# A change to a kernel

A Trainium2 kernel in raw Bass. Each change is traced through the code before it is run; then its result is given, and at the end why.

## The inputs

From the reference program:

~~~python
kernel_name = 'mk_vit_tower_d1_tok_img768_r4_cad461'
~~~

The reference program's inputs, by name, type and shape:

~~~text
x: float32 [64, 3, 96, 96]
L0_tok_ln1_g: float32 [768]
L0_tok_ln1_b: float32 [768]
L0_tok_W_lin: float32 [768, 192]
L0_tok_b_lin: float32 [192]
L0_tok_ln2_g: float32 [192]
L0_tok_ln2_b: float32 [192]
L0_tok_pos_embedding: float32 [1, 37, 192]
L0_tok_cls_token: float32 [1, 1, 192]
L0_attn_Wq: float32 [192, 512]
L0_attn_Wk: float32 [192, 512]
L0_attn_Wv: float32 [192, 768]
L0_attn_Wrk: float32 [32, 512]
L0_attn_r_w_bias: float32 [8, 64]
L0_attn_r_r_bias: float32 [8, 64]
L0_attn_Wo: float32 [768, 192]
L0_attn_bo: float32 [192]
L0_ffn_Wg: float32 [192, 8]
L0_ffn_W1: float32 [8, 192, 768]
L0_ffn_b1: float32 [8, 768]
L0_ffn_W2: float32 [8, 768, 192]
L0_ffn_b2: float32 [8, 192]
~~~

## The kernel

This version passes the check below. Parts that the changes do not touch are left out, as marked.

~~~python
from contextlib import ExitStack
import numpy as np
import concourse.bass as bass
from concourse import mybir
F32 = mybir.dt.float32
BF16 = mybir.dt.bfloat16
F32R = mybir.dt.float32r
I32 = mybir.dt.int32
ALU = mybir.AluOpType
ACT = mybir.ActivationFunctionType
AX = mybir.AxisListType
B, C, IMG, PATCH = 64, 3, 96, 16
NH = IMG // PATCH
D = 192
T = NH * NH + 1
H, K, V, F = 8, 64, 96, 32
R = 2 * T - 1
E, HID = 8, 4 * D
CAP = int(1.25 * B * T * 2 / E)
EPS = 1e-5
IPG = 3
G = IPG * T
NG = -(-B // IPG)
STEPS = NG // 2
ROWS = NG * G
LAST = B * T - (NG - 1) * G
G2 = 2 * G
KD = D // 2
HB = H // 2
WIDE = 640
SKEW = WIDE - 1
REL_IMG = T * SKEW
SPLIT = 96
PD = C * PATCH * PATCH
PC = PD // 128
XF = NH * PD
TAIL = 4
XW = D + TAIL
NT = -(-CAP // 128)
HALF = CAP // 2
HC = HID // 128
NQKV = 2 * H * K + H * V
HIGH_BY_DVE = (1, 3)
N_EARLY, N_CONST, N_QKV, N_AW = 5, 18, 12, 7
UNITS = NH * NH // 2
NF = NH // 2
N_FILL = 2
BY_ACT = ((10, 14), (14, NG))
ND = 10
RANKED = [0, 1, 5, 6, 2, 3, 7, 4, 8, 9, 10]
SLOTS_AFTER = {2: 0, 4: 1, 5: 2, 6: 3, 7: 4, 8: 5, 9: 6}
OWN_BEFORE = {0: (0, 4), 4: (10, 14), 5: (4, 10), 8: (14, NG)}
HALF_ULP = 2.0 ** -25
BIG = 1.0e6
assert NG % 2 == 0 and 36 * WIDE + H * R <= REL_IMG
BLOCKS = ((0, 0), (0, 1), (0, 2), (1, 0), (1, 1))
def head_at(j):
    return j % HB * 2 + j // HB
def is_step(s, n):
    return isinstance(s, int) and s == n
def tile_rows(i):
    return min(128, CAP - 128 * i)
def build(nc, x, ln1_g, ln1_b, W_lin, b_lin, ln2_g, ln2_b, pos_embedding, cls_token,
          Wq, Wk, Wv, Wrk, r_w_bias, r_r_bias, Wo, bo, Wg, W1, b1, W2, b2,
          c_ident, c_block, c_ind, c_pos, c_iota, c_upper, c_real, c_tok, c_blank, out):
    h_dram = nc.dram_tensor("h_tokens", [ROWS, D], F32).ap()
    rel_dram = nc.dram_tensor("rel_scores", [NG * IPG * REL_IMG + WIDE], F32).ap()
    xbuf = nc.dram_tensor("routed_rows", [E * CAP, XW], F32).ap()
    with ExitStack() as ctx:
        def sb(name, shape, dt=F32):
            return ctx.enter_context(nc.sbuf_tensor(name, shape, dt))
        phase = ctx.enter_context(ExitStack())
        def early(name, shape, dt=F32):
            return phase.enter_context(nc.sbuf_tensor(name, shape, dt))
        def sem(name):
            return ctx.enter_context(nc.semaphore(name))
        PS = ctx.enter_context(nc.psum_tensor("PS", [128, 8, 512], F32))
        ident = sb("ident", [128, 128])
        eidx = sb("eidx", [128, E])
        h_all = sb("h_all", [G, NG + 2, D])
        b1s = sb("b1s", [128, 2, HC])
        b2s = sb("b2s", [128, 2, D])
        first = sb("first", [128, 2, NT])
        wsel = sb("wsel", [128, 2, NT])
        wtmp = sb("wtmp", [128, 2, NT])
        dsti = sb("dsti", [128, 2, NT], I32)
        wh = early("wh", [128, 3, NQKV], F32R)
        wl = early("wl", [128, 2, NQKV], F32R)
        wide = early("wide", [128, (NH // 2) * XF])
        block = early("block", [G, G])
        ind = early("ind", [G, IPG])
        pos_f = early("pos_f", [F, R])
        iota8 = early("iota8", [G, 2, E])
        upper = early("upper", [G, G])
# ... lines 95 to 114 left out
        def carve(memory):
            at = [0]
            def piece(parts, n, dt=F32):
                words = n if dt is F32 else n // 2
                a, at[0] = at[0], at[0] + words
                assert at[0] <= memory.shape[1]
                v = memory[0:parts, a:a + words]
                return v if dt is F32 else v.bitcast(dt)
            return piece
# ... lines 124 to 139 left out
        RT = NG - 14
# ... lines 141 to 193 left out
        narrow = narrow_stage.enter_context(nc.sbuf_tensor("narrow", [128, 60 * D], F32))
# ... lines 195 to 205 left out
        before = [piece(G, ROWS, BF16).rearrange("p (i n) -> p i n", i=NG) for _ in range(2)]
        sgn[0] = piece(G, 4 * ROWS, BF16).rearrange("p (j i n) -> p j i n", j=4, i=NG)
        narrow_stage.close()
        woh = early("woh", [128, HC, D], F32R)
        wol = early("wol", [128, HC, D], F32R)
        oTh = early("oTh", [128, 2, HC * G], F32R)
        oTl = early("oTl", [128, 2, HC * G], F32R)
        phase.close()
        w1r = sb("w1r", [128, 3, HID])
        w2r = sb("w2r", [128, HC, D])
        xe = sb("xe", [128, 2, NT, XW])
        w1h = sb("w1h", [128, 3, HID], F32R)
        w1l = sb("w1l", [128, 2, HID], F32R)
        w2h = sb("w2h", [128, HC, D], F32R)
        w2l = sb("w2l", [128, HC, D], F32R)
        xeT = sb("xeT", [128, 3, CAP], F32R)
        hTh = sb("hTh", [128, HC, CAP], F32R)
        hTl = sb("hTl", [128, HC, CAP], F32R)
        hf = sb("hf", [128, 2, CAP])
        ye = sb("ye", [128, 2, NT, D])
        acc = sb("acc", [128, 2, NT, D])
        s_const = sem("const_loaded")
        s_early = sem("tok_weights_loaded")
        s_x = [[sem(f"x_loaded{j}_{f}") for f in range(2)] for j in range(NH // 2)]
        s_aw = sem("attn_weights_loaded")
        s_set = sem("memsets_done")
        s_setv = sem("dve_consts_done")
# ... lines 233 to 315 left out
        s_eb = [sem(f"expert_biases_loaded{p}") for p in range(2)]
# ... lines 317 to 320 left out
        s_w2h = sem("w2_high")
        s_w2l = sem("w2_low")
# ... lines 323 to 329 left out
        s_ye = sem("y_scaled")
        s_di = sem("dest_ready")
        s_zw = sem("w1_low_zeros")
# ... lines 333 to 336 left out
        def bc(ap, shape):
            return ap.to_broadcast(shape)
        def heads(bank, n):
            return PS[0:G, bank:bank + 2, :].rearrange("p a (h t) -> p (a h) t", h=HB)[:, :, 0:n]
        def hidden_bank(c):
            return 2 + 2 * (c % 3)
        def both_banks(bank):
            return PS[:, bank:bank + 2, :].rearrange("p a n -> p (a n)")[:, 0:CAP]
        blk = ctx.enter_context(nc.Block())
        @blk.sync
        def _(sp):
            def load_x(j):
                for f in range(2):
                    for u in range(2):
                        sp.dma_start(wide[64 * u:64 * u + 64, j * XF + f * (XF // 2):j * XF + (f + 1) * (XF // 2)],
                                     x[2 * j + u][:, f * (XF // 2):(f + 1) * (XF // 2)]).then_inc(s_x[j][f], 16)
# ... lines 353 to 367 left out
            sp.dma_start(blank[:, :], c_blank).then_inc(s_const, 16)
            sp.dma_start(g2B[:, :], bc(row(ln2_g), [128, D])).then_inc(s_const, 16)
            sp.dma_start(b2B[:, :], bc(row(ln2_b), [128, D])).then_inc(s_const, 16)
            for n in range(NH):
                src = pos_embedding[0, 1 + n * NH:1 + (n + 1) * NH, :].rearrange("(a t) d -> a (t d)", a=1)
                sp.dma_start(posB[64 * (n % 2):64 * (n % 2) + 64, n // 2, :],
                             bc(src, [64, NH * D])).then_inc(s_const, 16)
            sp.dma_start(clsB[:, 0, :], bc(cls_token[0], [64, D])).then_inc(s_const, 16)
            sp.dma_start(clsB[:, 1, :], bc(pos_embedding[0, 0:1, :], [64, D])).then_inc(s_const, 16)
            load_x(2)
            sp.dma_start(wrk[:, :], Wrk).then_inc(s_aw, 16)
            sp.dma_start(rwb[:, :], r_w_bias).then_inc(s_aw, 16)
            sp.dma_start(rrb[:, :], r_r_bias).then_inc(s_aw, 16)
            sp.dma_start(wo[:, :, :], Wo.rearrange("(c p) d -> p c d", p=128)).then_inc(s_aw, 16)
            sp.dma_start(boB[:, :], bc(row(bo), [G, D])).then_inc(s_aw, 16)
            sp.dma_start(wg[:, :, :], Wg.rearrange("(k p) n -> p k n", k=2)).then_inc(s_aw, 16)
            sp.dma_start(tok[:, :], c_tok).then_inc(s_aw, 16)
# ... lines 385 to 387 left out
            sp.dma_start(xbuf[0:n0].rearrange("(p n) w -> p n w", p=128),
                         bc(blank[:, :].rearrange("p (a w) -> p a w", a=1), [128, n0 // 128, XW])).then_inc(s_fill, 16)
            sp.dma_start(xbuf[n0:E * CAP], blank[0:E * CAP - n0, :]).then_inc(s_fill, 16)
            hv = h_dram[0:B * T, :].rearrange("(b t) d -> b t d", t=T)
            for j in range(NH // 2):
# ... lines 393 to 402 left out
                if j == 0:
# ... lines 404 to 409 left out
                    for W in (Wq, Wk, Wv):
                        n = W.shape[1]
                        for p0, b_, r0, rows_ in ((0, 0, 0, 128), (0, 1, 0, 64), (64, 1, 128, 64), (0, 2, 64, 128)):
                            sp.dma_start(wraw[p0:p0 + rows_, b_, at:at + n], W[r0:r0 + rows_]).then_inc(s_qkv, 16)
                        at += n
            for j in range(NH // 2):
# ... lines 416 to 421 left out
            def rows_of(start, n, pitch):
                return rel_dram[bass.ds(start, n * pitch)].rearrange("(p w) -> p w", w=pitch)[:, 0:H * R]
# ... lines 424 to 443 left out
            def load_w1(e):
                w = W1[bass.ds(e, 1)]
                half = w.rearrange("a (c p) n -> p (a c) n", p=64)
                sp.dma_start(w1r[:, 0, :], w.rearrange("a d n -> d (a n)")[0:128]).then_inc(s_w1r, 16)
                sp.dma_start(w1r[0:64, 1, :], half[:, 0, :]).then_inc(s_w1r, 16)
                sp.dma_start(w1r[64:128, 1, :], half[:, 2, :]).then_inc(s_w1r, 16)
                sp.dma_start(w1r[:, 2, :], w.rearrange("a d n -> d (a n)")[64:192]).then_inc(s_w1r, 16)
            def load_w2(e):
                sp.dma_start(w2r[:, :, :], W2[bass.ds(e, 1)].rearrange("a (c p) d -> p (a c) d", p=128)
                             ).then_inc(s_w2r, 16)
            def load_biases(e, p):
                sp.dma_start(b1s[:, p], b1[bass.ds(e, 1)].rearrange("a p c -> p (a c)")).then_inc(s_eb[p], 16)
                sp.dma_start(b2s[:, p], bc(b2[bass.ds(e, 1)], [128, D])).then_inc(s_eb[p], 16)
            def load_rows(e, p):
                full = CAP // 128
                sp.dma_start(xe[:, p, 0:full],
                             xbuf[bass.ds(e * CAP, full * 128)].rearrange("(n q) w -> q n w", q=128)
                             ).then_inc(s_ex[p], 16)
                sp.dma_start(xe[0:CAP - full * 128, p, full],
                             xbuf[bass.ds(e * CAP + full * 128, CAP - full * 128)]).then_inc(s_ex[p], 16)
            for g in range(2):
                sp.wait_ge(s_h1[g], STEPS)
            og = out[0:(NG - 1) * G].rearrange("(g p) d -> p g d", p=G)
            for p0, p1 in ((0, SPLIT), (SPLIT, G)):
                sp.dma_start(og[p0:p1], h_all[p0:p1, 0:NG - 1]).then_inc(s_out, 16)
# ... lines 469 to 478 left out
            def load_next(e, p, more):
                sp.wait_ge(s_w1h, e)
                sp.wait_ge(s_w1l, e)
                load_w1(e)
                sp.wait_ge(s_w2h, e)
                sp.wait_ge(s_w2l, e)
                load_w2(e)
                if more:
                    sp.wait_ge(s_di, e)
                    sp.wait_ge(s_xep, e)
                    load_rows(e + 1, 1 - p)
                    sp.wait_ge(s_hg, e * HC)
                    sp.wait_ge(s_ye, e * NT)
                    load_biases(e + 1, 1 - p)
            load_next(1, 1, True)
            with sp.Fori(1, E // 2 - 1) as i:
                load_next(i * 2, 0, True)
                load_next(i * 2 + 1, 1, True)
            load_next(E - 2, 0, True)
            load_next(E - 1, 1, False)
            sp.wait_ge(s_fill, 16 * N_FILL)
            sp.wait_ge(s_ys, 16 * NT * E)
        @blk.tensor
        def _(pe):
            pe.wait_ge(s_early, 16 * N_EARLY)
# ... lines 504 to 509 left out
            def tok_transpose(u):
                j, w = units[u]
                if w % (NH // 2) == 0:
                    pe.wait_ge(s_x[j][w // (NH // 2)], 32)
                if u >= 2:
                    pe.wait_ge(s_tTa, u - 1)
                for c in range(PC):
                    last = pe.transpose(PS[:, 2 * (u % 2) + c // 3, 128 * (c % 3):128 * (c % 3) + 128],
                                        xv[:, j, w, 128 * c:128 * c + 128], ident[:, :])
                last.then_inc(s_tT, 1)
            def tok_product(u):
                pe.wait_ge(s_tTa, u + 1)
                if u == 3:
                    pe.wait_ge(s_cb, 1)
                if u >= 4:
                    pe.wait_ge(s_tze, u - 3)
                for c in range(PC):
                    last = pe.matmul(PS[:, 4 + u % 4, 0:D], xTt[:, u % 2, c, :], W_cen[:, c, :],
                                     start=(c == 0), stop=(c == PC - 1))
                last.then_inc(s_tz, 1)
            tok_transpose(0)
            for c in range(PC):
                pe.matmul(PS[:, 7, 0:D], bc(bb1[:, c:c + 1], [128, 128]), W_raw[:, c, :], start=(c == 0), stop=False)
            pe.matmul(PS[:, 7, 0:D], ones[0:1, :], blin[:, :], start=False, stop=True).then_inc(s_brow, 1)
            pe.wait_ge(s_wc, 1)
            for u in range(len(units)):
# ... lines 536 to 545 left out
            def rows_transposed(s):
                pe.wait_ge(s_xn, s + 1)
                if not is_step(s, 0):
                    pe.wait_ge(s_v[1], s)
                for g in range(2):
                    for k in range(2):
                        last = pe.transpose(PS[:, 2, k * G2 + g * G:k * G2 + (g + 1) * G],
                                            xn[:, g, k * 64:k * 64 + 128], ident[0:G, 0:G])
                last.then_inc(s_xTp, 1)
            def project(m2, w0, bank, done):
                for m in (2 * m2, 2 * m2 + 1):
                    for nth, (w, b_) in enumerate(BLOCKS):
                        lhsT = (wh, wl)[w][:, b_, w0 + m * 128:w0 + (m + 1) * 128]
                        last = pe.matmul(PS[:, bank, (m % 2) * G2:(m % 2 + 1) * G2], lhsT, xT[:, b_, :],
                                         start=(nth == 0 and m % 2 == 0), stop=(nth == len(BLOCKS) - 1),
                                         skip_group_check=True)
                last.then_inc(done, 1)
            def relative(g):
                for h in range(H):
                    q0 = 64 * (h % 2)
                    last = pe.matmul(PS[0:G, (6, 0)[g] + h % 2, (h // 2) * R:(h // 2 + 1) * R],
                                     qr[q0:q0 + 64, h // 2, g * G:(g + 1) * G], rk[q0:q0 + 64, h // 2, :],
                                     start=(h // 2 == 0), stop=True, skip_group_check=True)
                last.then_inc(s_rp[g], 1)
            def probs_transposed(g):
                for j in range(H):
                    last = pe.transpose(heads(4 - 2 * g, G)[:, j, :], pb[:, g, j * G:(j + 1) * G], ident[0:G, 0:G])
                last.then_inc(s_ptp[g], 1)
            def probs_values(g):
                for j in range(H):
                    h = head_at(j)
                    last = pe.matmul(heads(4 - 2 * g, V)[:, j, :],
                                     pT[:, g, j * G:(j + 1) * G], v_sb[:, g, h * V:(h + 1) * V],
                                     start=(j % HB == 0), stop=True, skip_group_check=True)
                last.then_inc(s_op[g], 1)
            def outputs_transposed(g):
                for c in range(HC):
                    last = pe.transpose(PS[:, (6, 4)[g] + c // 3, (c % 3) * G:(c % 3 + 1) * G],
                                        o_sb[:, g, c * 128:(c + 1) * 128], ident[0:G, 0:G])
                last.then_inc(s_otp[g], 1)
            def output_product(g):
                for c in range(HC):
                    at = slice(c * G, (c + 1) * G)
                    pe.matmul(PS[0:G, g, 0:D], oTh[:, g, at], woh[:, c, :], start=(c == 0), stop=False)
                    pe.matmul(PS[0:G, g, 0:D], oTh[:, g, at], wol[:, c, :], start=False, stop=False)
                    last = pe.matmul(PS[0:G, g, 0:D], oTl[:, g, at], woh[:, c, :], start=False, stop=(c == HC - 1))
                last.then_inc(s_wop[g], 1)
            def values(g):
                for n in range(2):
                    at = 2 * H * K + n * HB * V
                    for nth, (w, b_) in enumerate(BLOCKS):
                        last = pe.matmul(PS[0:G, 2 * g + n, 0:HB * V], xT[:, b_, g * G:(g + 1) * G],
                                         (wh, wl)[w][:, b_, at:at + HB * V],
                                         start=(nth == 0), stop=(nth == len(BLOCKS) - 1))
                last.then_inc(s_vp[g], 1)
            def content(g):
                for h in range(H):
                    q0 = 64 * (h % 2)
                    last = pe.matmul(heads(4 + 2 * g, G)[:, h % 2 * HB + h // 2, :],
                                     qw[q0:q0 + 64, h // 2, g * G:(g + 1) * G],
                                     kT[q0:q0 + 64, h // 2, g * G:(g + 1) * G],
                                     start=(h // 2 == 0), stop=True, skip_group_check=True)
                last.then_inc(s_sp[g], 1)
            def gate_rows(s):
                for g in range(2):
                    pe.wait_ge(s_xr[g], s + 1)
                    for k in range(2):
                        last = pe.transpose(PS[0:KD, 3, k * G2 + g * G:k * G2 + (g + 1) * G],
                                            xn2[:, g, k * KD:(k + 1) * KD], ident[0:G, 0:G])
                last.then_inc(s_xrp, 1)
            def gate(s):
                pe.wait_ge(s_xrT, s + 1)
                for g in range(2):
                    for k in range(2):
                        last = pe.matmul(PS[0:G, 3, g * E:(g + 1) * E], xnT[:, k, g * G:(g + 1) * G], wg[:, k, :],
                                         start=(g == 0 and k == 0), stop=(k == 1), skip_group_check=True)
                last.then_inc(s_lp, 1)
# ... lines 623 to 727 left out
            for nth, j in enumerate(2 * q + a for q in RANKED for a in range(2)):
# ... lines 729 to 732 left out
                else:
                    pe.wait_ge(s_sgn, lot[0] + 1)
                pe.wait_ge(s_own, [a <= j < b_ for a, b_ in OWN_BEFORE.values()].index(True) + 1)
                if nth % 2 == 0 and nth >= 4:
                    pe.wait_ge(s_slot, nth // 2 - 1)
# ... lines 738 to 749 left out
            def expert_rows(e, p, i2, e_before=None):
                pe.wait_ge(s_ex[p], i2 * 32 + 32)
                for k in range(2):
                    if k == 1 and e_before is not None:
                        pe.wait_ge(s_hg, e_before * HC + 4)
                    for i in range(NT):
                        n = tile_rows(i)
                        last = pe.transpose(PS[:, 2 * k + i // 4, 128 * (i % 4):128 * (i % 4) + n],
                                            xe[0:n, p, i, k * 64:k * 64 + 128], ident[0:n, 0:n])
                last.then_inc(s_xep, 1)
            def hidden(e, first):
                pe.wait_ge(s_xeh, e + 1)
                pe.wait_ge(s_xel, e + 1)
                pe.wait_ge(s_w1h, e + 1)
                pe.wait_ge(s_w1l, e + 1)
                if first:
                    pe.wait_ge(s_zw, 1)
                for c in range(HC):
                    if c == 1 and not first:
                        pe.wait_ge(s_ye, e * NT)
                    if c >= 3:
                        pe.wait_ge(s_hg, e * HC + c - 2)
                    w = slice(c * 128, (c + 1) * 128)
                    for n in range(2):
                        for nth, (hl, b_) in enumerate(BLOCKS):
                            last = pe.matmul(PS[:, hidden_bank(c) + n, 0:HALF], (w1h, w1l)[hl][:, b_, w],
                                             xeT[:, b_, n * HALF:(n + 1) * HALF],
                                             start=(nth == 0), stop=(nth == len(BLOCKS) - 1))
                    last.then_inc(s_hp, 1)
            def results(e):
                pe.wait_ge(s_w2h, e + 1)
                pe.wait_ge(s_w2l, e + 1)
                pe.wait_ge(s_hg, e * HC + HC - 1)
                pe.wait_ge(s_hl, e * HC + HC - 1)
                for i in range(NT):
                    bank = 4 + i % 4
                    n = tile_rows(i)
                    if i >= 4:
                        pe.wait_ge(s_ye, e * NT + i - 3)
                    for c in range(HC):
                        if i == 0 and c == HC - 1:
                            pe.wait_ge(s_hg, e * HC + HC)
                            pe.wait_ge(s_hl, e * HC + HC)
                        at = slice(128 * i, 128 * i + n)
                        pe.matmul(PS[0:n, bank, 0:D], hTh[:, c, at], w2h[:, c, :], start=(c == 0), stop=False)
                        pe.matmul(PS[0:n, bank, 0:D], hTh[:, c, at], w2l[:, c, :], start=False, stop=False)
                        last = pe.matmul(PS[0:n, bank, 0:D], hTl[:, c, at], w2h[:, c, :], start=False,
                                         stop=(c == HC - 1))
                    last.then_inc(s_yp, 1)
            expert_rows(0, 0, 0)
            hidden(0, True)
            expert_rows(1, 1, 0, 0)
            results(0)
            with pe.Fori(0, E // 2 - 1) as i:
                hidden(i * 2 + 1, False)
                expert_rows(i * 2 + 2, 0, i + 1, i * 2 + 1)
                results(i * 2 + 1)
                hidden(i * 2 + 2, False)
                expert_rows(i * 2 + 3, 1, i + 1, i * 2 + 2)
                results(i * 2 + 2)
# ... lines 810 to 812 left out
        def _(act):
# ... lines 814 to 819 left out
            def rows_transposed(s):
                act.wait_ge(s_xTp, s + 1)
                nc.scalar.copy(xT[:, 0:2, :].rearrange("p k n -> p (k n)"), PS[:, 2, 0:2 * G2]).then_inc(s_xTh, 1)
            def queries(s, q, bias, done):
                for m in range(HB):
                    if m % 2 == 0:
                        act.wait_ge(s_qp, s * 2 + m // 2 + 1)
                    last = nc.scalar.activation(q[:, m, :], PS[:, 1 - m // 2, (m % 2) * G2:(m % 2 + 1) * G2],
                                                ACT.Identity, bias=bias[:, m:m + 1], scale=K ** -0.5)
                last.then_inc(done, 1)
            def relative(s, g):
                act.wait_ge(s_rp[g], s + 1)
                if not is_step(s, 0):
                    act.wait_ge(s_ro[g], 96 * s)
                nc.scalar.copy(rel[:, g, :].rearrange("p (a n) -> p a n", a=2),
                               PS[0:G, (6, 0)[g]:(8, 2)[g], 0:HB * R]).then_inc(s_re[g], 1)
            def outputs(s, g):
                act.wait_ge(s_otp[g], s + 1)
                nc.scalar.copy(oTh[:, g, :].rearrange("p (a n) -> p a n", a=2),
                               PS[:, (6, 4)[g]:(8, 6)[g], 0:3 * G]).then_inc(s_oth[g], 1)
            def values(s, g):
                act.wait_ge(s_vp[g], s + 1)
                nc.scalar.copy(v_sb[:, g, :].rearrange("p (a n) -> p a n", a=2),
                               PS[0:G, 2 * g:2 * g + 2, 0:HB * V]).then_inc(s_v[g], 1)
            def probs(s, g):
                act.wait_ge(s_sh[g], s + 1)
                nc.scalar.activation(
                    pb[:, g, :].rearrange("p (h i t) -> p h i t", h=H, i=IPG),
                    bc(sc[:, g, :].rearrange("p (h a t) -> p h a t", h=H, a=1), [G, H, IPG, T]),
                    ACT.Exp).then_inc(s_p[g], 1)
            def gate_rows(s):
                act.wait_ge(s_xrp, s + 1)
                nc.scalar.copy(xnT[:, :, :].rearrange("p k n -> p (k n)"), PS[0:KD, 3, 0:2 * G2]).then_inc(s_xrT, 1)
            def logits(s):
                act.wait_ge(s_lp, s + 1)
                nc.scalar.copy(logit[:, bass.ds(2 * s, 2), :],
                               PS[0:G, 3, 0:2 * E].rearrange("p (g e) -> p g e", g=2)).then_inc(s_l, 1)
            act.wait_ge(s_qkv, 16 * N_QKV)
            nc.scalar.copy(wh[:, :, :], wraw[:, :, :]).then_inc(s_wh, 1)
            act.wait_ge(s_aw, 16 * N_AW)
            nc.scalar.copy(woh[:, :, :], wo[:, :, :]).then_inc(s_woh, 1)
            rows_transposed(0)
            def step(s):
# ... lines 863 to 910 left out
            def w1_high(e):
                act.wait_ge(s_w1r, e * 64 + 64)
                act.wait_ge(s_hp, e * HC) if not is_step(e, 0) else None
                nc.scalar.copy(w1h[:, :, :], w1r[:, :, :]).then_inc(s_w1h, 1)
            def rows_high(e):
                act.wait_ge(s_xep, e + 1)
                for k in range(2):
                    last = nc.scalar.copy(xeT[:, k, :], both_banks(2 * k))
                last.then_inc(s_xeh, 1)
            def expert(e, p, i2, first):
                act.wait_ge(s_w2r, e * 16 + 16)
                if not first:
                    act.wait_ge(s_yp, e * NT)
                nc.scalar.copy(w2h[:, :, :], w2r[:, :, :]).then_inc(s_w2h, 1)
                act.wait_ge(s_eb[p], i2 * 32 + 32)
                for c in range(HC):
                    act.wait_ge(s_hp, e * HC + c + 1)
                    src = PS[:, hidden_bank(c):hidden_bank(c) + 2, 0:HALF]
                    if not first or c >= 2:
                        act.wait_ge(s_hl, e * HC + c - 1)
                    last = nc.scalar.activation(hf[:, c % 2, :].rearrange("p (a n) -> p a n", a=2), src, ACT.Gelu,
                                                bias=b1s[:, p, c:c + 1])
                    if c not in HIGH_BY_DVE:
                        last = nc.scalar.activation(hTh[:, c, :].rearrange("p (a n) -> p a n", a=2), src, ACT.Gelu,
                                                    bias=b1s[:, p, c:c + 1])
                    last.then_inc(s_hg, 1)
            act.wait_ge(s_cnt, NG)
            w1_high(0)
# ... lines 939 to 947 left out
                    w1_high(e + 1)
            expert(E - 1, 1, E // 2 - 1, False)
        @blk.vector
        def _(dve):
            v = nc.vector
            def ch(ins):
                dve.drain()
            v.memset(ones[:, :], 1.0)
            v.memset(zeros[:, :], 0.0).then_inc(s_set, 1)
            v.memset(meanw[:, :], 1.0 / PD).then_inc(s_set, 1)
            v.memset(h_all[:, NG:NG + 2, :], 0.0)
            v.memset(onesb[:, :], 1.0)
            v.memset(nhalf[:, :], -0.5).then_inc(s_setv, 1)
            v.memset(wl[0:64, 1, :].bitcast(F32), 0.0)
            dve.wait_ge(s_early, 16 * N_EARLY)
            for c in range(PC):
                last = v.tensor_scalar(W_cen[:, c, :], W_raw[:, c, :], g1[:, c:c + 1], None, ALU.mult)
            last.then_inc(s_gw, 1)
            dve.wait_ge(s_gw, 1)
            def ln1_stats(j, w):
                if w % (NH // 2) == 0:
                    dve.wait_ge(s_x[j][w // (NH // 2)], 32)
                for q in range(2):
                    v.bn_stats(bn1[:, j, w, q, :], xv[:, j, w, q * (PD // 2):(q + 1) * (PD // 2)])
            def ln1_end(j):
                dve.drain()
                for w in range(NH):
                    last = v.bn_aggr(mv1[:, j, w, :], bn1[:, j, w, :, :])
                ch(last)
                v.tensor_scalar(ve1[:, j, :], mv1[:, j, :, 1], EPS, None, ALU.add).then_inc(s_v1, 1)
            dve.wait_ge(s_mean, 1)
            for c in range(PC):
# ... lines 980 to 987 left out
            def ln2_stats(j, f):
                ws = range(f * NF, (f + 1) * NF)
                dve.wait_ge(s_tze, j * NH + (f + 1) * NF)
                for w in ws:
                    last = v.bn_stats(bnt[:, j, w, :], zt[:, j, w, :])
                ch(last)
                for w in ws:
                    last = v.bn_aggr(mvt[:, j, w, :], bnt[:, j, w, :])
                ch(last)
                v.tensor_scalar(vet[:, j, f * NF:(f + 1) * NF], mvt[:, j, f * NF:(f + 1) * NF, 1], EPS, None, ALU.add
                                ).then_inc(s_v2, 1)
            def ln2_rows(j, f):
                dve.wait_ge(s_r2, 2 * j + f + 1)
                for w in range(f * NF, (f + 1) * NF):
                    last = v.tensor_scalar(zt[:, j, w, :], zt[:, j, w, :], mvt[:, j, w, 0:1], rst[:, j, w:w + 1],
                                           ALU.subtract, ALU.mult)
                last.then_inc(s_tn, 1)
            for j in range(NH // 2):
                dve.wait_ge(s_r1, j + 1)
                for w in range(NH):
                    u = j * NH + w
                    dve.wait_ge(s_tz, u + 1)
                    v.scalar_tensor_tensor(zt[:, j, w, :], PS[:, 4 + u % 4, 0:D], rs1[:, j, w:w + 1], cB[:, :],
                                           ALU.mult, ALU.add).then_inc(s_tze, 1)
                    if j + 1 < NH // 2:
                        ln1_stats(j + 1, w)
# ... lines 1014 to 1025 left out
            v.tensor_tensor(z3, z3, posB[:, NH // 2 - 1, NF * D:].rearrange("p (w d) -> p w d", w=NF),
                            ALU.add).then_inc(s_ht_last, 1)
            dve.wait_ge(s_const, 16 * N_CONST)
            dve.wait_ge(s_wh, 1)
            v.tensor_tensor(wl[:, 0, :], wraw[:, 0, :], wh[:, 0, :].bitcast(F32), ALU.subtract)
            v.tensor_tensor(wl[64:128, 1, :], wraw[64:128, 2, :], wh[64:128, 2, :].bitcast(F32),
                            ALU.subtract).then_inc(s_wl, 1)
            dve.wait_ge(s_rkp, 1)
            v.tensor_copy(rk[:, :, :].rearrange("p m r -> p (m r)"), PS[:, 6, 0:HB * R]).then_inc(s_rk, 1)
            def ln1_var(s):
                for g in range(2):
                    ch(v.bn_stats(st[:, :], h_all[:, 2 * s + g, :]))
                    ch(v.bn_aggr(mv[:, g, :], st[:, :]))
                v.tensor_scalar(ve[:, :], mv[:, :, 1], EPS, None, ALU.add).then_inc(s_va, 1)
            def ln1_rows(s):
                dve.wait_ge(s_ra, s + 1)
                for g in range(2):
                    last = v.tensor_scalar(xn[:, g, :], h_all[:, 2 * s + g, :], mv[:, g, 0:1], rs[:, g:g + 1],
                                           ALU.subtract, ALU.mult)
                last.then_inc(s_xn, 1)
            def rows_low(s):
                dve.wait_ge(s_xTh, s + 1)
                ch(v.tensor_tensor(xT[:, 2, :], PS[:, 2, G2:2 * G2], xT[:, 1, :].bitcast(F32), ALU.subtract))
                v.tensor_tensor(xT[0:64, 1, :], PS[0:64, 2, 0:G2], xT[0:64, 0, :].bitcast(F32),
                                ALU.subtract).then_inc(s_xT, 1)
            def keys(s):
                for m2 in range(2):
                    dve.wait_ge(s_kp, s * 2 + m2 + 1)
                    v.tensor_copy(kT[:, 2 * m2:2 * m2 + 2, :].rearrange("p m n -> p (m n)"),
                                  PS[:, 2 + m2, 0:2 * G2]).then_inc(s_k, 1)
            def softmax(s):
                for g in range(2):
# ... lines 1058 to 1069 left out
                    v.tensor_tensor(a3, a3, bc(mx[:, g, :].rearrange("p (h a) -> p h a", a=1), [G, H, T]),
                                    ALU.subtract).then_inc(s_sh[g], 1)
            def masked(s):
                for g in range(2):
# ... lines 1074 to 1086 left out
            def outputs_low(s, g):
                dve.wait_ge(s_oth[g], s + 1)
                part = lambda t: t[:, g, :].rearrange("p (a n) -> p a n", a=2)
                v.tensor_tensor(part(oTl), PS[:, (6, 4)[g]:(8, 6)[g], 0:3 * G], part(oTh).bitcast(F32),
                                ALU.subtract).then_inc(s_ot[g], 1)
# ... lines 1092 to 1147 left out
            def lowest(src, m):
                ch(v.tensor_tensor(tmp8[:, :, :], src, col(m[:, :]), ALU.is_equal))
                ch(v.scalar_tensor_tensor(tmp8[:, :, :], tmp8[:, :, :], -8.0, io8, ALU.mult, ALU.add))
            def one_hot(k, ii):
                ch(v.tensor_reduce(ii[:, :], tmp8[:, :, :], AX.X, ALU.min))
                ch(v.tensor_tensor(oh[:, k], io, col(ii[:, :]), ALU.is_equal))
# ... lines 1154 to 1157 left out
            ch(v.tensor_reduce(m2[:, :], l2[:, :, :], AX.X, ALU.max))
            v.tensor_tensor(ex[:, :], m2[:, :], m1[:, :], ALU.subtract).then_inc(s_d, 1)
            lowest(l2[:, :, :], m2)
            dve.wait_ge(s_e, 1)
            ch(v.tensor_scalar(w01[:, 0, :], ex[:, :], 1.0, None, ALU.add))
            ch(v.reciprocal(w01[:, 0, :], w01[:, 0, :]))
            v.tensor_scalar(prio[:, :], w01[:, 0, :], -0.75, -0.25, ALU.add, ALU.max).then_inc(s_prio, 1)
            v.tensor_tensor(w01[:, 1, :], w01[:, 0, :], ex[:, :], ALU.mult)
            one_hot(1, i2)
# ... lines 1167 to 1171 left out
            v.tensor_scalar(prio_up[:, :], prio[:, :], HALF_ULP, None, ALU.add)
            v.tensor_scalar(prio_dn[:, :], prio[:, :], -HALF_ULP, None, ALU.add).then_inc(s_nudge, 1)
            v.tensor_copy(xr_all[:, :, D], w01[:, 0, :])
            v.tensor_copy(xr_all[:, :, D + 1], w01[:, 1, :])
# ... lines 1176 to 1189 left out
            def compare(j):
                pj = prow[:, j * G:(j + 1) * G]
                if j >= 2:
                    dve.wait_ge(s_cnt, 2 * RANKED.index(j // 2 - 1) + j % 2 + 1)
                for a, b_, op in ((0, j, ALU.is_le), (j + 1, NG, ALU.is_lt)):
                    if b_ > a:
                        last = v.tensor_tensor(before[j % 2][:, a:b_, :],
                                               bc(pj.rearrange("p (a n) -> p a n", a=1), [G, b_ - a, G]),
                                               bc(prio[:, a:b_].rearrange("p (i a) -> p i a", a=1),
                                                  [G, b_ - a, G]), op)
                last.then_inc(s_bef, 1)
            def compare_own(a, b_):
                tiles = [G, b_ - a, G]
                if b_ > 12:
                    dve.wait_ge(s_pba, 1)
                p3 = prow[:, a * G:b_ * G].rearrange("p (j n) -> p j n", j=b_ - a)
                l3 = bc(lower_by[:, :].rearrange("p (a n) -> p a n", a=1), tiles)
                ch(v.tensor_tensor(nudged[:, a:b_, :], p3, l3, ALU.subtract))
                v.tensor_tensor(own[:, a:b_, :], nudged[:, a:b_, :],
                                bc(prio[:, a:b_].rearrange("p (j a) -> p j a", a=1), tiles),
                                ALU.is_lt).then_inc(s_own, 1)
            def slots(nth):
# ... lines 1212 to 1221 left out
                v.scalar_tensor_tensor(sloti[:, :, w2], keep[:, :, w2], -BIG, slot[:, :, w2], ALU.mult,
                                       ALU.add).then_inc(s_slot, 1)
            for j in range(ND):
                if j in OWN_BEFORE:
# ... lines 1226 to 1231 left out
            def w1_low(e):
                dve.wait_ge(s_w1h, e + 1)
                v.tensor_tensor(w1l[:, 0, :], w1r[:, 0, :], w1h[:, 0, :].bitcast(F32), ALU.subtract)
                v.tensor_tensor(w1l[64:128, 1, :], w1r[64:128, 2, :], w1h[64:128, 2, :].bitcast(F32),
                                ALU.subtract).then_inc(s_w1l, 1)
            def rows_low(e, p):
                dve.wait_ge(s_xeh, e + 1)
                ch(v.tensor_tensor(xeT[:, 2, :], both_banks(2), xeT[:, 1, :].bitcast(F32), ALU.subtract))
                v.tensor_tensor(xeT[0:64, 1, :], both_banks(0)[0:64], xeT[0:64, 0, :].bitcast(F32),
                                ALU.subtract).then_inc(s_xel, 1)
            def routing(e, p, i):
                t = lambda n: xe[:, p, :, D + n]
                ch(v.tensor_scalar(first[:, p, :], t(2), eidx[:, bass.ds(e, 1)], None, ALU.is_equal))
                ch(v.tensor_tensor(wtmp[:, p, :], first[:, p, :], t(0), ALU.mult))
                ch(v.tensor_scalar(first[:, p, :], first[:, p, :], -1.0, 1.0, ALU.mult, ALU.add))
                ch(v.tensor_tensor(wsel[:, p, :], first[:, p, :], t(1), ALU.mult))
                v.tensor_tensor(wsel[:, p, :], wsel[:, p, :], wtmp[:, p, :], ALU.add).then_inc(s_wsel, 1)
                if not is_step(i, 0):
                    dve.wait_ge(s_ys, (i * 2 + p - 1) * (16 * NT))
                v.tensor_copy(dsti[:, p, :], t(3)).then_inc(s_di, 1)
            def hidden_low(e, first):
                dve.wait_ge(s_w2h, e + 1)
                v.tensor_tensor(w2l[:, :, :], w2r[:, :, :], w2h[:, :, :].bitcast(F32), ALU.subtract
                                ).then_inc(s_w2l, 1)
                for c in range(HC):
                    dve.wait_ge(s_hg, e * HC + c + 1)
                    if c in HIGH_BY_DVE:
                        ch(v.tensor_copy(hTh[:, c, :], hf[:, c % 2, :]))
                    v.tensor_tensor(hTl[:, c, :], hf[:, c % 2, :], hTh[:, c, :].bitcast(F32), ALU.subtract
                                    ).then_inc(s_hl, 1)
            def results(e, p, i, more):
                dve.wait_ge(s_eb[p], i * 32 + 32)
                dve.wait_ge(s_acc, e * (16 * NT) + 16 * NT)
                for n in range(NT):
                    last = v.scalar_tensor_tensor(acc[:, p, n, :], b2s[:, p, :], wsel[:, p, n:n + 1],
                                                  acc[:, p, n, :], ALU.mult, ALU.add)
                ch(last)
                for n in range(NT):
                    if more and n == 2:
                        w1_low(e + 1)
                    dve.wait_ge(s_yp, e * NT + n + 1)
                    r = tile_rows(n)
                    v.scalar_tensor_tensor(ye[0:r, p, n, :], PS[0:r, 4 + n % 4, 0:D], wsel[0:r, p, n:n + 1],
                                           acc[0:r, p, n, :], ALU.mult, ALU.add).then_inc(s_ye, 1)
            v.memset(w1l[0:64, 1, :].bitcast(F32), 0.0).then_inc(s_zw, 1)
            w1_low(0)
            rows_low(0, 0)
            routing(0, 0, 0)
            hidden_low(0, True)
            rows_low(1, 1)
            results(0, 0, 0, True)
            routing(1, 1, 0)
            with dve.Fori(0, E // 2 - 1) as i:
                for p in (1, 0):
                    e = i * 2 + 2 - p
                    hidden_low(e, False)
                    rows_low(e + 1, 1 - p)
                    results(e, p, i + 1 - p, True)
                    routing(e + 1, 1 - p, i + 1)
            hidden_low(E - 1, False)
            results(E - 1, 1, E // 2 - 1, False)
        @blk.gpsimd
        def _(pool):
            p_ = nc.gpsimd
            def rsqrt(o, i):
                return p_.tensor_tensor(o, i, nhalf[0:i.shape[0], 0:i.shape[1]], ALU.pow)
            pool.wait_ge(s_setv, 1)
            def rstd1(j):
                pool.wait_ge(s_v1, j + 1)
                rsqrt(rs1[:, j, :], ve1[:, j, :]).then_inc(s_r1, 1)
            def rstd2(j, f):
                pool.wait_ge(s_v2, 2 * j + f + 1)
                rsqrt(rst[:, j, f * NF:(f + 1) * NF], vet[:, j, f * NF:(f + 1) * NF]).then_inc(s_r2, 1)
            def rows(b_, n):
                return bc(b_[:, :].rearrange("p (a d) -> p a d", a=1), [128, n, D])
            def positions(j):
                pv = posB[:, j, :].rearrange("p (w d) -> p w d", w=NH)
                p_.tensor_tensor(pv, pv, rows(b2B, NH), ALU.add).then_inc(s_pos, 1)
            def finish(j, f):
                pool.wait_ge(s_tn, 2 * j + f + 1)
                pool.wait_ge(s_pos, j + 1)
                zh = zt[:, j, f * NF:(f + 1) * NF]
                p_.tensor_tensor(zh, zh, rows(g2B, NF), ALU.mult)
                pool.drain()
                p_.tensor_tensor(zh, zh, posB[:, j, f * NF * D:(f + 1) * NF * D].rearrange("p (w d) -> p w d", w=NF),
                                 ALU.add).then_inc(s_ht, 1)
            rstd1(0)
            rstd2(0, 0)
            rstd1(1)
            rstd2(0, 1)
            pool.wait_ge(s_const, 16 * N_CONST)
            p_.tensor_tensor(clsP[:, :], clsB[:, 0, :], clsB[:, 1, :], ALU.add).then_inc(s_cls, 1)
            positions(0)
            finish(0, 0)
# ... lines 1326 to 1337 left out
            def ln1(s):
                pool.wait_ge(s_va, s + 1)
                rsqrt(rs[:, :], ve[:, :]).then_inc(s_ra, 1)
            def bias(s):
                pool.wait_ge(s_xn, s + 1)
                hs = h_all[:, bass.ds(2 * s, 2), :]
                p_.tensor_tensor(hs, hs, bc(boB[:, :].rearrange("p (a d) -> p a d", a=1), [G, 2, D]),
                                 ALU.add).then_inc(s_hb, 1)
            def ln2(s):
                for g in range(2):
                    pool.wait_ge(s_vb[g], s + 1)
                    rsqrt(rs2[:, g:g + 1], ve2[:, g:g + 1]).then_inc(s_rb[g], 1)
                for g in range(2):
                    pool.wait_ge(s_xr[g], s + 1)
                    p_.tensor_copy(xr_all[:, 2 * s + g, 0:D], xn2[:, g, :]).then_inc(s_xrc[g], 1)
# ... lines 1353 to 1365 left out
            for nth, g in enumerate(2 * q + a for q in RANKED for a in range(2)):
                if nth % 2 == 0:
                    pool.wait_ge(s_slot, nth // 2 + 1)
                for k in range(2):
                    p_.indirect_dma_start(xbuf, bass.IndirectOffsetOnAxis(ap=sloti[:, k, g:g + 1], axis=0),
                                          xr_all[:, g, :], None, bounds_check=E * CAP - 1,
                                          oob_is_err=False).then_inc(s_sct, 16)
            pool.wait_ge(s_sct, 16 * 2 * NG)
            p_.memset(acc[:, :, :, :], 0.0).then_inc(s_acc0, 1)
            pool.wait_ge(s_acc0, 1)
            def expert(e, p):
# ... lines 1377 to 1379 left out
                else:
                    pool.wait_ge(s_ys, 16 * NT * e)
                for n in range(NT):
                    r = tile_rows(n)
                    p_.indirect_dma_start(acc[0:r, p, n, :], None, out,
                                          bass.IndirectOffsetOnAxis(ap=dsti[0:r, p, n:n + 1], axis=0),
                                          bounds_check=B * T - 1, oob_is_err=False).then_inc(s_acc, 16)
                for n in range(NT):
                    r = tile_rows(n)
                    pool.wait_ge(s_ye, e * NT + n + 1)
                    p_.indirect_dma_start(out, bass.IndirectOffsetOnAxis(ap=dsti[0:r, p, n:n + 1], axis=0),
                                          ye[0:r, p, n, :], None, bounds_check=B * T - 1,
                                          oob_is_err=False).then_inc(s_ys, 16)
            for e in range(E):
                expert(e, e % 2)
_INS = ["x", "L0_tok_ln1_g", "L0_tok_ln1_b", "L0_tok_W_lin", "L0_tok_b_lin", "L0_tok_ln2_g", "L0_tok_ln2_b",
# ... lines 1396 to 1418 left out
def kernel(**inputs):
# ... lines 1420 to 1424 left out
    for name, a in feed:
# ... lines 1426 to 1437 left out
        args.append(nc.dram_tensor(name, a.shape, mybir.dt.from_np(a.dtype), kind="ExternalInput").ap())
    args.append(nc.dram_tensor("out", (B * T, D), F32, kind="ExternalOutput").ap())
# ... lines 1440 to 1443 left out
~~~

## The check

Each version is built for the chip and then run in the instruction-level simulator with its race detector on. The run must end, and the outputs must be finite and agree with the reference within bounds. A version can fail by a data race, a semaphore race, a deadlock, NaN or inf, wrong values, a read of memory that it has not written, or a refusal by the build. The simulator fills memory that was never written with NaN and refuses most reads of bytes that still belong to an earlier tile. The race detector takes semaphore waits and drains, with what follows from them, as order. Queue order serves between TensorE's matmuls and transposes, except in the row-tile case below; on another engine it does not order a compute instruction's write after an earlier compute instruction's read, whatever the distance. It also counts as data races, when nothing orders them, two engines on one PSUM bank and 32-partition quadrant, reads included; two matmuls from different row tiles of one tiling mode into one bank and quadrant; and two Pool instructions in which different Q7 cores both read or both write the same 16 partitions, the cores being counted from each operand's start partition. A wait on an engine's compute instruction covers its earlier compute instructions. Most reads of SBUF or PSUM bytes last written under another tensor's name are refused, padding included.

## Change 1, to the kernel above

~~~diff
--- before.py
+++ after.py
@@ -77,9 +77,9 @@
         PS = ctx.enter_context(nc.psum_tensor("PS", [128, 8, 512], F32))
         ident = sb("ident", [128, 128])
         eidx = sb("eidx", [128, E])
+        one_row = sb("one_row", [1, 128])
         h_all = sb("h_all", [G, NG + 2, D])
         b1s = sb("b1s", [128, 2, HC])
-        b2s = sb("b2s", [128, 2, D])
         first = sb("first", [128, 2, NT])
         wsel = sb("wsel", [128, 2, NT])
         wtmp = sb("wtmp", [128, 2, NT])
@@ -216,8 +216,10 @@
         xe = sb("xe", [128, 2, NT, XW])
         w1h = sb("w1h", [128, 3, HID], F32R)
         w1l = sb("w1l", [128, 2, HID], F32R)
-        w2h = sb("w2h", [128, HC, D], F32R)
-        w2l = sb("w2l", [128, HC, D], F32R)
+        w2hl = sb("w2hl", [128, HC, 2, D], F32R)
+        b2r = sb("b2r", [1, 2, D])
+        b2hl = sb("b2hl", [1, 2, D], F32R)
+        onesr = sb("onesr", [1, 128], F32R)
         xeT = sb("xeT", [128, 3, CAP], F32R)
         hTh = sb("hTh", [128, HC, CAP], F32R)
         hTl = sb("hTl", [128, HC, CAP], F32R)
@@ -453,7 +455,7 @@
                              ).then_inc(s_w2r, 16)
             def load_biases(e, p):
                 sp.dma_start(b1s[:, p], b1[bass.ds(e, 1)].rearrange("a p c -> p (a c)")).then_inc(s_eb[p], 16)
-                sp.dma_start(b2s[:, p], bc(b2[bass.ds(e, 1)], [128, D])).then_inc(s_eb[p], 16)
+                sp.dma_start(b2r[:, p], b2[bass.ds(e, 1)]).then_inc(s_eb[p], 16)
             def load_rows(e, p):
                 full = CAP // 128
                 sp.dma_start(xe[:, p, 0:full],
@@ -488,7 +490,7 @@
                     sp.wait_ge(s_xep, e)
                     load_rows(e + 1, 1 - p)
                     sp.wait_ge(s_hg, e * HC)
-                    sp.wait_ge(s_ye, e * NT)
+                    sp.wait_ge(s_w2l, e)
                     load_biases(e + 1, 1 - p)
             load_next(1, 1, True)
             with sp.Fori(1, E // 2 - 1) as i:
@@ -791,10 +793,12 @@
                             pe.wait_ge(s_hg, e * HC + HC)
                             pe.wait_ge(s_hl, e * HC + HC)
                         at = slice(128 * i, 128 * i + n)
-                        pe.matmul(PS[0:n, bank, 0:D], hTh[:, c, at], w2h[:, c, :], start=(c == 0), stop=False)
-                        pe.matmul(PS[0:n, bank, 0:D], hTh[:, c, at], w2l[:, c, :], start=False, stop=False)
-                        last = pe.matmul(PS[0:n, bank, 0:D], hTl[:, c, at], w2h[:, c, :], start=False,
-                                         stop=(c == HC - 1))
+                        pe.matmul(PS[0:n, bank, 0:2 * D], hTh[:, c, at],
+                                  w2hl[:, c, :, :].rearrange("p a d -> p (a d)"), start=(c == 0), stop=False)
+                        pe.matmul(PS[0:n, bank, 0:D], hTl[:, c, at], w2hl[:, c, 0, :], start=False, stop=False,
+                                  skip_group_check=True)
+                    last = pe.matmul(PS[0:n, bank, 0:2 * D], onesr[:, 0:n], b2hl[:, :, :].rearrange("p a d -> p (a d)"),
+                                     start=False, stop=True, skip_group_check=True)
                     last.then_inc(s_yp, 1)
             expert_rows(0, 0, 0)
             hidden(0, True)
@@ -921,8 +925,9 @@
                 act.wait_ge(s_w2r, e * 16 + 16)
                 if not first:
                     act.wait_ge(s_yp, e * NT)
-                nc.scalar.copy(w2h[:, :, :], w2r[:, :, :]).then_inc(s_w2h, 1)
                 act.wait_ge(s_eb[p], i2 * 32 + 32)
+                nc.scalar.copy(b2hl[:, 0, :], b2r[:, p, :])
+                nc.scalar.copy(w2hl[:, :, 0, :], w2r[:, :, :]).then_inc(s_w2h, 1)
                 for c in range(HC):
                     act.wait_ge(s_hp, e * HC + c + 1)
                     src = PS[:, hidden_bank(c):hidden_bank(c) + 2, 0:HALF]
@@ -957,6 +962,7 @@
             v.memset(meanw[:, :], 1.0 / PD).then_inc(s_set, 1)
             v.memset(h_all[:, NG:NG + 2, :], 0.0)
             v.memset(onesb[:, :], 1.0)
+            v.memset(one_row[:, :], 1.0)
             v.memset(nhalf[:, :], -0.5).then_inc(s_setv, 1)
             v.memset(wl[0:64, 1, :].bitcast(F32), 0.0)
             dve.wait_ge(s_early, 16 * N_EARLY)
@@ -1249,9 +1255,10 @@
                 if not is_step(i, 0):
                     dve.wait_ge(s_ys, (i * 2 + p - 1) * (16 * NT))
                 v.tensor_copy(dsti[:, p, :], t(3)).then_inc(s_di, 1)
-            def hidden_low(e, first):
+            def hidden_low(e, p):
                 dve.wait_ge(s_w2h, e + 1)
-                v.tensor_tensor(w2l[:, :, :], w2r[:, :, :], w2h[:, :, :].bitcast(F32), ALU.subtract
+                v.tensor_tensor(b2hl[:, 1, :], b2r[:, p, :], b2hl[:, 0, :].bitcast(F32), ALU.subtract)
+                v.tensor_tensor(w2hl[:, :, 1, :], w2r[:, :, :], w2hl[:, :, 0, :].bitcast(F32), ALU.subtract
                                 ).then_inc(s_w2l, 1)
                 for c in range(HC):
                     dve.wait_ge(s_hg, e * HC + c + 1)
@@ -1260,35 +1267,37 @@
                     v.tensor_tensor(hTl[:, c, :], hf[:, c % 2, :], hTh[:, c, :].bitcast(F32), ALU.subtract
                                     ).then_inc(s_hl, 1)
             def results(e, p, i, more):
-                dve.wait_ge(s_eb[p], i * 32 + 32)
                 dve.wait_ge(s_acc, e * (16 * NT) + 16 * NT)
-                for n in range(NT):
-                    last = v.scalar_tensor_tensor(acc[:, p, n, :], b2s[:, p, :], wsel[:, p, n:n + 1],
-                                                  acc[:, p, n, :], ALU.mult, ALU.add)
-                ch(last)
                 for n in range(NT):
                     if more and n == 2:
                         w1_low(e + 1)
                     dve.wait_ge(s_yp, e * NT + n + 1)
                     r = tile_rows(n)
-                    v.scalar_tensor_tensor(ye[0:r, p, n, :], PS[0:r, 4 + n % 4, 0:D], wsel[0:r, p, n:n + 1],
-                                           acc[0:r, p, n, :], ALU.mult, ALU.add).then_inc(s_ye, 1)
-            v.memset(w1l[0:64, 1, :].bitcast(F32), 0.0).then_inc(s_zw, 1)
+                    last = v.scalar_tensor_tensor(acc[0:r, p, n, :], PS[0:r, 4 + n % 4, D:2 * D],
+                                                  wsel[0:r, p, n:n + 1], acc[0:r, p, n, :], ALU.mult, ALU.add)
+                    if n % 2 == 0:
+                        continue
+                    ch(last)
+                    for m in (n - 1, n):
+                        r = tile_rows(m)
+                        v.scalar_tensor_tensor(ye[0:r, p, m, :], PS[0:r, 4 + m % 4, 0:D], wsel[0:r, p, m:m + 1],
+                                               acc[0:r, p, m, :], ALU.mult, ALU.add).then_inc(s_ye, 1)
+            v.tensor_copy(onesr[:, :], one_row[:, :])
             w1_low(0)
             rows_low(0, 0)
             routing(0, 0, 0)
-            hidden_low(0, True)
+            hidden_low(0, 0)
             rows_low(1, 1)
             results(0, 0, 0, True)
             routing(1, 1, 0)
             with dve.Fori(0, E // 2 - 1) as i:
                 for p in (1, 0):
                     e = i * 2 + 2 - p
-                    hidden_low(e, False)
+                    hidden_low(e, p)
                     rows_low(e + 1, 1 - p)
                     results(e, p, i + 1 - p, True)
                     routing(e + 1, 1 - p, i + 1)
-            hidden_low(E - 1, False)
+            hidden_low(E - 1, 1)
             results(E - 1, 1, E // 2 - 1, False)
         @blk.gpsimd
         def _(pool):
~~~

### Trace

1. Hunks in order.
 - Allocation, persistent: `one_row` [1,128] added, `b2s` removed.
 - Allocation, expert phase: `w2h` and `w2l` merged into `w2hl` [128,HC,2,D]. `b2r`, `b2hl` and `onesr` added, each on one partition.
 - SP `load_biases`: the second DMA fills `b2r[:, p]`, still on `s_eb[p]`.
 - SP `load_next`: `s_ye >= e*NT` becomes `s_w2l >= e`.
 - PE `results`: a 2D-wide product, a D-wide product and a closing bias row in banks 4 to 7.
 - ACT `expert`: the `s_eb` wait moves up, and a copy to `b2hl[:, 0]` is added.
 - DVE start: memset of `one_row`.
 - DVE `hidden_low`: parameter `p`, low part of b2, output to `w2hl[:, :, 1]`.
 - DVE `results`: the b2s loop and its `s_eb` wait go. `acc` takes PSUM columns D:2D, and `ye` is made in pairs.
 - DVE expert start: the memset of `w1l[0:64, 1]` with `.then_inc(s_zw, 1)` goes, and a copy to `onesr` takes its place.
 - DVE calls: `hidden_low` gets the parity.

2. Space. CAP = int(1.25·64·37·2/8) = 740, so NT = 6 and the last tile has 100 rows. `w2hl` takes 6·2·192·4 = 9216 bytes per partition, as the two old tensors did together. The persistent part changes by 512 − 1536 = −1024. The expert part gains 1536 + 1536 + 512 = 3584, for a net of +2560. The printed expert-phase tensors sum to roughly 136 KiB-scale figures (h_all 18432, hTh and hTl 17760 each, the rest below 10 KB each), far below the usable SBUF. Space does not refuse it.

3. Are the new PE operands legal? The wide product writes 2·192 = 384 fp32 columns, 1536 bytes, inside one 2 KiB bank. The bias row has K = 1: `onesr[:, 0:n]` is [1,n] and the `b2hl` view is [1,384], both F32R and both starting at partition 0. The output is PS[0:n, bank, 0:384]. The shapes match.

4. Does accumulation hold in the bank? For c = 0 the wide product has `start=True` and sets the bits of columns 0:384. The `hTl` product then adds on 0:192, and later wide products add on 0:384. The bias row adds b2 high to 0:192 and b2 low to 192:384. The Trainium skill's PSUM page says a first_mm clears the bits over the whole bank in the written quadrants. Only one start occurs per tile and bank, so no partial sum is cut. The sum of both halves is hTh·w2h + hTl·w2h + hTh·w2l + b2, as intended.

5. Does pairing `ye` block PE? Tile i = 4 waits for `s_ye >= e*NT + 1`. DVE makes ye 0 and ye 1 after `s_yp >= e*NT + 2`, and PE finishes tiles 0 to 3 without a `s_ye` wait. Tile 5 needs e*NT + 2, which the same pair gives. Pairs (2,3) and (4,5) follow, and NT = 6 is even, so no tile is left over. Closed.

6. Is the `acc` update ordered before its read? `ch(last)` drains after the odd tile, which covers both acc writes of the pair. `w1_low(e + 1)` sits at n == 2, before that tile's work, and touches other buffers. The gather into acc is covered by `s_acc >= e*96 + 96`.

7. Is b2 ordered? ACT waits `s_eb[p] >= i2*32 + 32`, then copies `b2hl[:, 0]` and then `w2hl[:, :, 0]` with `s_w2h`. A wait on an engine's compute instruction covers its earlier compute instructions, so DVE's `s_w2h >= e + 1` covers both. The copies overwrite what PE read for e − 1 only after `s_yp >= e*NT`. DVE's low parts are both covered by `s_w2l`, on which PE waits. SP reloads `b2r[:, 1-p]` after `s_w2l >= e`, so DVE's read for e − 1 is finished, and ACT's read precedes that through `s_w2h`. The old wait protected `b2s`, which no longer exists. The initial `load_biases` calls are in left-out lines.

8. `onesr` is written by DVE from `one_row` at the expert start. Many drains (`ch`) lie between the `one_row` memset and this copy, and PE's first use comes after `s_w2l >= 1`, a later DVE instruction. Nothing reads it unwritten.

9. What waited on the removed memset? In PE `hidden`, unchanged: `if first:` then `pe.wait_ge(s_zw, 1)`. The call is `hidden(0, True)`. The only printed increment of `s_zw` was on the removed line. The replacement, `v.tensor_copy(onesr[:, :], one_row[:, :])`, carries no `then_inc`. Could another memset stand in? The early `v.memset(wl[0:64, 1, :].bitcast(F32), 0.0)` writes `wl`, not `w1l`, and has no increment. `w1_low` increments `s_w1l` only and writes `w1l[:, 0]` and `w1l[64:128, 1]`. So `s_zw` stays at 0.

10. Trip e = 0 on PE: `expert_rows(0, 0, 0)` runs and raises `s_xep` to 1. `hidden(0, True)` passes `s_xeh >= 1`, `s_xel >= 1`, `s_w1h >= 1` and `s_w1l >= 1`, then stops at `s_zw >= 1` with the value 0. `s_hp` never rises. ACT stops at `s_hp >= 1` in its c loop. DVE finishes `w2hl[:, :, 1]` and stops at `s_hg >= 1`. Pool stops at `s_ye >= 1` and SP in `load_next` or at `s_ys`. No engine can move.

11. The same removal leaves `w1l[0:64, 1, :]` unwritten under that name. `BLOCKS` includes (1, 1), so `hidden` would read it with all 128 partitions. That read stands behind the wait that is never met, so it is not reached.

12. Weighing: the bias, pairing and PSUM changes hold on the printed lines. The lost increment of `s_zw` stops PE on every schedule at the first expert, before the unwritten `w1l` half can be read. The left-out lines are unchanged by the diff and print no other source of `s_zw`. The forecast is a deadlock at `hidden(0, True)`.

Verdict before the run: it deadlocks (chance of passing: 3 in 100).

### Result

The version failed with a data race.

~~~text
RaceCondition: Single-core race (core 0)
WRITE(wide) without proper synchronization with prior op WRITE(b2r) that updates expert_biases_loaded0 to 32, but this WRITE only waited on expert_biases_loaded0 >= 0. The prior op is SDMA packets on HWDGE queue of SP (qSPDynamicHW) engines 0 (#260 on engine 0).
Prior Instruction I-275 :  SP DMACopy out=[dt.float32@b2r_set:[[384, 1], [1, 192]]] in=[dt.float32@L0_ffn_b2_set:[[192, 1], [1, 192]]] queue=qSPDynamicHW mode=Copy oob_is_err=True cce_op=AluOpType.bypass single_packet=False ant_dge_precooked=True  update:S[expert_biases_loaded0]+=16
Current Instruction I-2952 : ACT Activation out=[dt.bfloat16@wide_set+5883:[[27648, 111], [2442, 8], [1, 111]]] in=[dt.float32@wide_set+1554:[[13824, 111], [1, 888]], dt.float32@prio_up_set+9:[[22, 111], [1, 1]], -1, 0] func=ActivationFunctionType.Sign 
~~~

## Trying a fix

The message names two unordered writes to the same bytes: SP's I-275 fills `b2r` and raises `expert_biases_loaded0` to 32, and ACT's I-2952, a Sign pass, writes into `wide` having waited only for 0. The removed `b2s` was persistent; the change allocates `b2r` after `phase.close()`. By the printed sizes it begins 47808 bytes into the reused space, while `wide` spans 35840 to 91136. The first `load_biases` call, likely in a left-out line, runs before `wide` is finished with. A repair needs memory of its own for `b2r`: the old place of `b2s`, of equal size. Delaying the load would need a left-out line. `one_row` moves into the expert phase, so that the persistent total returns to its old value. The missing `s_zw` increment of step 9 and the unwritten half of step 11 need the memset back.

~~~diff
--- before.py
+++ after.py
@@ -78,7 +78,7 @@
         ident = sb("ident", [128, 128])
         eidx = sb("eidx", [128, E])
-        one_row = sb("one_row", [1, 128])
         h_all = sb("h_all", [G, NG + 2, D])
         b1s = sb("b1s", [128, 2, HC])
+        b2r = sb("b2r", [1, 2, D])
         first = sb("first", [128, 2, NT])
         wsel = sb("wsel", [128, 2, NT])
@@ -218,6 +218,6 @@
         w1l = sb("w1l", [128, 2, HID], F32R)
         w2hl = sb("w2hl", [128, HC, 2, D], F32R)
-        b2r = sb("b2r", [1, 2, D])
         b2hl = sb("b2hl", [1, 2, D], F32R)
+        one_row = sb("one_row", [1, 128])
         onesr = sb("onesr", [1, 128], F32R)
         xeT = sb("xeT", [128, 3, CAP], F32R)
@@ -963,5 +963,4 @@
             v.memset(h_all[:, NG:NG + 2, :], 0.0)
             v.memset(onesb[:, :], 1.0)
-            v.memset(one_row[:, :], 1.0)
             v.memset(nhalf[:, :], -0.5).then_inc(s_setv, 1)
             v.memset(wl[0:64, 1, :].bitcast(F32), 0.0)
@@ -1283,7 +1282,9 @@
                         v.scalar_tensor_tensor(ye[0:r, p, m, :], PS[0:r, 4 + m % 4, 0:D], wsel[0:r, p, m:m + 1],
                                                acc[0:r, p, m, :], ALU.mult, ALU.add).then_inc(s_ye, 1)
-            v.tensor_copy(onesr[:, :], one_row[:, :])
+            v.memset(w1l[0:64, 1, :].bitcast(F32), 0.0).then_inc(s_zw, 1)
             w1_low(0)
             rows_low(0, 0)
+            ch(v.memset(one_row[:, :], 1.0))
+            v.tensor_copy(onesr[:, :], one_row[:, :])
             routing(0, 0, 0)
             hidden_low(0, 0)
~~~

`b2r` no longer shares bytes with `wide`, and the persistent total equals that of the passing kernel. The memset gives `hidden(0, True)` its count and its zeros. `one_row` and `onesr` are written after `rows_low(0, 0)` has waited for `s_xeh`, and before the `s_w2l` increment on which PE waits. The remaining risks are the shifted expert tensors over left-out early ones, and the K = 1 product, which the first fault hid. Chance of passing: 82 in 100.

The patched version stopped with an error in the simulator.

~~~text
RuntimeError: Attempt to read from psum tensor PS but that data is in the middle of an accumulation group. 
~~~

### A second try, on top of the first

The run shows that the data race is gone, and the simulator now stops at another fault, which the first one hid: a read of `PS` in the middle of an accumulation group. The message names neither bank nor instruction. In PE `results`, the wide product at c == 0 opens a group over columns 0 to 384 with `start=True` and no `skip_group_check`; the later wide products continue it with `stop=False`. The change moved the only `stop=True` to the bias row and gave that row `skip_group_check=True`, so the group's record likely stays open when DVE reads bank 4. A repair can close the group with a checked product over the same columns. The bias row covers exactly these, so it loses the exemption; the narrower `hTl` product keeps its own. Exempting the wide products instead would loosen the check.

~~~diff
--- before.py
+++ after.py
@@ -799,5 +799,5 @@
                                   skip_group_check=True)
                     last = pe.matmul(PS[0:n, bank, 0:2 * D], onesr[:, 0:n], b2hl[:, :, :].rearrange("p a d -> p (a d)"),
-                                     start=False, stop=True, skip_group_check=True)
+                                     start=False, stop=True)
                     last.then_inc(s_yp, 1)
             expert_rows(0, 0, 0)
~~~

The bias row now ends the group that the wide products opened, over the same 384 columns and n partitions, before `s_yp` lets DVE read. A K = 1 product already closes a checked K = 128 group in the bank 7 row of `blin`. The exempt `hTl` product in between may still confuse the record, and later reads, the pairing of `ye` and the loop trips have not yet been reached; these are the smaller risks. Chance of passing: 82 in 100.

The patched version passed the check.

The run confirms the whole patch, not each hunk alone, and not on a chip. It cures the race and the missing `s_zw` count; the last edit leaves the product's flags as they were and ends its exemption from the group check, so it only satisfies that check and leaves the sums as they were. It gives up the persistent `one_row`. "Delaying the load would need a left-out line" is false: `load_biases` is printed and could hold a wait, so memory of its own was one repair and not the only one (the wait was not run). The first load stands in lines 469 to 478, which are left out, so its missing order is known from the message alone.

## Why change 1 failed

Tensors made after `phase.close()` may take over the bytes of the early ones, so the first write into one of them, by a DMA or an engine, must be ordered after the last use of whatever lay there. Before the change `b2s` was made ahead of the early tensors and shared nothing with them.

The second fault has its own rule: the simulator lets PSUM of a checked accumulation group be read only once that group is closed, and the runs bear out that a product exempt from the check does not close a checked group. Before the change the last `hTl` product closed it unexempted.

On a chip the first fault could do harm. The Trainium skill's DMA page makes the completion semaphore the ordering available, and ACT had not waited for this load. If the DMA lands first, signs replace bias values; if it lands after them but before PE has read them, bias replaces signs (not run). The second would likely not: the skill's PSUM page finds no observable effect of `last_mm` on hardware.

The trace in hindsight. Step 2 stopped short, though its byte changes are right; its figure of roughly 136 KiB counts `h_all`, a persistent tensor, among the expert-phase ones, which come to 120144 bytes. It separated "The persistent part" from "The expert part" but used the split only to add bytes, and never asked which earlier tensors' bytes `b2r` takes over. Step 7 closed b2's ordering for the loop trips and left the initial load at the remark that its calls are in left-out lines, although `load_next` fetches biases only for `e + 1`, so experts 0 and 1 must be loaded before it.

The printed code raised the suspicion: `b1s` and `b2s`, filled by the same `load_biases`, both stood before the `early` tensors, and `load_biases` itself contains no wait.

Step 4 is right about the sums but did not ask which product closes the group for the check: the one `stop=True` of PE `results` carried `skip_group_check=True`, while the wide products that open the group did not.

Steps 9 and 10 found a real further fault on the printed lines: no printed line increments `s_zw`. The race stopped the run first, so the hang was never run. The patched version restores the memset of `w1l[0:64, 1, :]` with its increment, which also answers step 11. Step 12's statement that the bias and PSUM changes hold on the printed lines is false twice over: in the place of `b2r` and in the exempt bias row.

To carry over. When a buffer is placed among the allocations made after a phase closes, find which earlier tensors owned its bytes, and check that its first write, not only the loop's later ones, is ordered after their last use. When a new product ends an accumulation group, check that it closes the group under the same checking as the product that opened it.
